# A change to a kernel

A Trainium2 kernel in raw Bass. Each change is traced through the code before it is run; then its result is given, and at the end why.

## The inputs

From the reference program:

~~~python
kernel_name = 'mk_adj_resnorm_d2_adj_r2_2d63a9'
~~~

The reference program's inputs, by name, type and shape:

~~~text
x: float32 [3327, 128]
adj: float32 [3327, 3327]
L0_gnn_W1: float32 [64, 128]
L0_gnn_W2: float32 [64, 64]
L0_gnn_W3: float32 [64, 128]
L0_gnn_U1: float32 [2, 128, 128]
L0_gnn_U2: float32 [2, 128, 128]
L0_gnn_ln_g: float32 [128]
L0_gnn_ln_b: float32 [128]
L1_gnn_gat_W: float32 [3, 128, 128]
L1_gnn_gat_a: float32 [3, 256, 1]
L1_gnn_edge_Wih: float32 [384, 128]
L1_gnn_edge_Whh: float32 [384, 128]
L1_gnn_edge_bih: float32 [384]
L1_gnn_edge_bhh: float32 [384]
L1_gnn_node_Wih: float32 [384, 128]
L1_gnn_node_Whh: float32 [384, 128]
L1_gnn_node_bih: float32 [384]
L1_gnn_node_bhh: float32 [384]
~~~

## The kernel

This version passes the check below. Parts that the changes do not touch are left out, as marked.

~~~python
from contextlib import ExitStack
import concourse.bass as bass
from concourse import mybir
F32 = mybir.dt.float32
I32 = mybir.dt.int32
BF16 = mybir.dt.bfloat16
ALU = mybir.AluOpType
ACT = mybir.ActivationFunctionType
AX = mybir.AxisListType
P = 128
NEG = -9.0e15
EPS = 1e-5
# ... lines 13 to 66 left out
class Search:
# ... lines 68 to 149 left out
        eng.tensor_tensor(both("cut"), both("value"), tau, ALU.max)
# ... lines 151 to 153 left out
            eng.scalar_tensor_tensor(self.hit[:, k, :], tops[k], one("cut", k), tops[k], ALU.is_gt, ALU.mult,
                                     accum_out=one("above", k))
            eng.scalar_tensor_tensor(self.cum[:, k, :], tops[k], one("cut", k), tops[k], ALU.is_ge, ALU.mult,
                                     accum_out=one("best", k))
# ... lines 158 to 175 left out
        step = FIRST_STEP
# ... lines 177 to 216 left out
        eng.tensor_tensor(all_of("cut"), all_of("value"), all_of("tau"), ALU.max)
# ... lines 218 to 220 left out
            eng.scalar_tensor_tensor(hit8[:, k, :], top8[:, k, :], one("cut", k), top8[:, k, :],
                                     ALU.is_gt, ALU.mult, accum_out=one("above", k))
# ... lines 223 to 238 left out
        cut = all_of("cut").unsqueeze(2).to_broadcast([P, tiles, 3])
# ... lines 240 to 289 left out
        eng.scalar_tensor_tensor(work, e, one("cut"), e, ALU.is_gt, ALU.mult, accum_out=one("above"))
        eng.tensor_scalar(one("r_was"), one("known"), 0.5, None, ALU.is_lt)
        eng.drain()
        eng.scalar_tensor_tensor(work, e, one("cut"), e, ALU.is_lt, ALU.mult, accum_out=one("r_below"))
# ... lines 294 to 305 left out
        step = FIRST_STEP
# ... lines 307 to 351 left out
        eng.tensor_scalar(self.step_levels[:, k, :], self.steps[:, k, :], one("cut"), None, ALU.mult)
# ... lines 353 to 367 left out
        eng.tensor_scalar(self.hits[:, :], self.index[:, :], self.one("cut", k), None, ALU.mult)
# ... lines 369 to 375 left out
        eng.tensor_scalar(self.drops[:, :], self.index[:, 0:8], self.one("cut", k), None, ALU.mult)
# ... lines 377 to 389 left out
    def select(self, eng, k, e_pad, kind, flag, regs, both_ways):
# ... lines 391 to 445 left out
def layer0(nc, d, dims, H, ident):
# ... lines 447 to 458 left out
    with ExitStack() as ctx:
# ... lines 460 to 561 left out
        with nc.Block() as block:
# ... lines 563 to 573 left out
                    with eng.Fori(0, PAIRS) as q:
                        for k in range(2):
                            eng.wait_ge(adj_free, seq(hop, q, k) + 1)
                            eng.dma_start(adj[k][:, :], d["adjT"][bass.ds((q * 2 + k) * P, P), :]).then_inc(adj_loaded[k], 16)
                eng.wait_ge(addedA, 2 * PAIRS)
                eng.wait_ge(addedR, UNITS)
            @block.gpsimd
            def _(eng):
                eng.sem_inc(hop_done, 2)
                eng.memset(ident[:, :], 0.0)
                for k in (0, 2):
                    eng.memset(XR[k][:, :, P:P + 1], 1.0)
                eng.drain()
                eng.affine_select(out=ident[:, :], in_=ident[:, :], compare_op=ALU.not_equal, fill=1.0,
                                  base=0, pattern=[[-1, P]], channel_multiplier=1)
                eng.drain()
                eng.sem_inc(consts, 1)
                eng.wait_ge(loaded, 16 * N_LOADS)
                for step in range(2):
                    eng.wait_ge(lg_free, 2 + step * STEP_CH + PROJ)
                    def give_q(p, k):
                        eng.wait_ge(qs_free, seq(step, p, k) + 1)
                        eng.tensor_copy(qs[k][0:DA, :], qT[:, bass.ds((p * 2 + k) * P, P)])
                        eng.drain()
                        eng.sem_inc(qs_ready, 1)
                    def give_attended(p):
                        if step == 0:
                            eng.wait_ge(xTA_ready, turn_of(step, p) + 1)
                            for k in range(2):
                                eng.tensor_copy(XR[1][:, bass.ds(p * 2 + k, 1), 0:P], rowA[k][:, :].unsqueeze(1))
                            eng.tensor_copy(XT[:, bass.ds(p * 2 * P, 2 * P)], xT[:, :, :].rearrange("p a n -> p (a n)"))
                        eng.wait_ge(zsA_ready, turn_of(step, p) + 2)
                        eng.tensor_tensor(H[:, bass.ds(p * 2, 2), :], H[:, bass.ds(p * 2, 2), :], zsA[:, :, :], ALU.add)
                        eng.drain()
                        eng.sem_inc(addedA, 1)
                    def scale_rows(u, s):
                        eng.wait_ge(inv_ready, u + 1)
                        for k in range(2):
                            eng.tensor_tensor(rawR[s][k][:, 0:P], rawR[s][k][:, 0:P],
                                              inv_sums[:, bass.ds(u * 2 + k, 1)].to_broadcast([P, P]), ALU.mult)
                        eng.drain()
                        eng.sem_inc(rowR_ready, 2)
                        for k in range(2):
                            eng.tensor_copy(XR[2][:, bass.ds(u * 2 + k, 1), 0:P], rawR[s][k][:, 0:P].unsqueeze(1))
                        eng.drain()
                        eng.sem_inc(hop_done, 1)
                    def add_rows(u, hop):
                        q = u - hop * PAIRS
                        eng.wait_ge(zsR_ready, u + 1)
                        eng.tensor_tensor(H[:, bass.ds(q * 2, 2), :], H[:, bass.ds(q * 2, 2), :], zsR[:, :, :], ALU.add)
                        eng.drain()
                        eng.sem_inc(addedR, 1)
                    def pair(p, b, rest):
                        if rest >= 2:
                            give_q(p + 2, 0)
                            give_q(p + 2, 1)
                        give_attended(p)
                    def pair_with_rows(p, b, rest, hop, next_hop):
                        if rest >= 2:
                            give_q(p + 2, 0)
                            give_q(p + 2, 1)
                        if at(p, PAIRS - 1):
                            give_attended(p)
                            for u, s in LATE:
                                add_rows(u, hop)
                        else:
                            for u, s in units_of(p, hop):
                                if hop == 0:
                                    scale_rows(u, s)
                                add_rows(u, hop)
                            give_attended(p)
                    def make_grid():
                        eng.memset(upto, 0.0)
                        eng.memset(ones, 1.0)
                        for k in range(2):
                            eng.memset(hot[k], 0.0)
                        for t in range(T):
                            eng.memset(XR[1][:, t, P:P + 1], float(t * P))
                        eng.drain()
                        eng.affine_select(out=upto, in_=upto, compare_op=ALU.is_gt, fill=1.0, base=0,
                                          pattern=[[-1, P]], channel_multiplier=1)
                        eng.drain()
                        eng.sem_inc(grid_ready, 1)
                    for p in range(2):
                        give_q(p, 0)
                        give_q(p, 1)
                    if step == 1:
                        make_grid()
                    if step == 0:
                        over_pairs(eng, pair, tail=3)
                    else:
                        over_pairs_with_rows(eng, pair_with_rows)
            @block.tensor
            def _(eng):
                eng.sem_inc(adj_free, 2)
                eng.sem_inc(qs_free, 2)
                eng.sem_inc(wT_free, 2)
                eng.wait_ge(loaded, 16 * N_LOADS)
                eng.wait_ge(consts, 1)
                eng.wait_ge(zeroed, 1)
                for step in range(2):
                    xa = XR[0] if step == 0 else XR[1]
                    def project(which, lhsT, rhs, c):
                        n = step * STEP_CH + which * NC + c
                        eng.wait_ge(lg_free, n + 1)
                        eng.matmul(lg[n % 2][0:DA, 0:rhs.shape[1]], lhsT, rhs, start=True, stop=True)\
                           .then_inc(lg_ready, 1)
                    def logit(p, k, c):
                        if c == 0 and at(p, PAIRS):
                            eng.wait_ge(taken_q_ready, 1)
                        elif c == 0:
                            eng.wait_ge(qs_ready, seq(step, p, k) + 1)
                        bank = chunk(step, 0, k, c) % 2
                        sl = cols(c, N)
                        eng.wait_ge(lg_free, chunk(step, p, k, c) + 1)
                        eng.matmul(lg[bank][:, 0:sl.stop - sl.start], qs[k][:, :], kT[:, sl],
                                   start=True, stop=True).then_inc(lg_ready, 1)
                        if c == NC - 1:
                            eng.drain()
                            eng.sem_inc(qs_free, 1)
                    def logits(p, k):
                        for c in range(NC):
                            logit(p, k, c)
                    def rows(u, hop):
                        xf = XR[0] if hop == 0 else XR[2]
                        for k in range(2):
                            eng.wait_ge(adj_loaded[k], (u + 1) * 16)
                            eng.wait_ge(accR_read, u * 2 + k + 1)
                            eng.matmul(accR[:, :], ident[:, :],
                                       xf[:, bass.ds((u - hop * PAIRS) * 2 + k, 1), :].rearrange("p a n -> p (a n)"),
                                       start=True, stop=False)
                            for j in range(T):
                                mm = eng.matmul(accR[:, :], adj[k][:, j * P:(j + 1) * P], xf[:, j, :],
                                                start=False, stop=(j == T - 1))
                            mm.then_inc(accR_ready, 1)
                            eng.drain()
                            eng.sem_inc(adj_free, 1)
                    def turn_rows(u, s):
                        eng.wait_ge(rowR_ready, u * 2 + 2)
                        for k in range(2):
                            mm = eng.transpose(xt[:, k, :], rawR[s][k][:, 0:P], ident[:, :])
                        mm.then_inc(xtR_ready, 1)
                    def update_rows(u, hop):
                        eng.wait_ge(xTR_ready, u + 1)
                        for k in range(2):
                            mm = eng.matmul(zp[:, k, :], xT[:, k, :], UT[:, 0, hop, :], start=True, stop=True)
                        mm.then_inc(zR_ready, 1)
                    def turn_flags(p):
                        eng.wait_ge(flags_ready, turn_of(step, p) + 1)
                        eng.wait_ge(rowA_ready, seq(step, p, 0) + 1)
                        for k in range(1 if at(p, PAIRS) else 2):
                            mm = eng.transpose(flagT[:, k, :], find.flags[:, k:k + 1], ident[:, :])
                        if step == 1 and not at(p, PAIRS):
                            eng.matmul(slots, ones, find.counts[:, 1, :], start=True, stop=False)
                            mm = eng.matmul(slots, upto, find.counts[:, 0, :], start=False, stop=True)
                        mm.then_inc(flagT_ready, 1)
                    def make_grid():
                        eng.wait_ge(grid_ready, 1)
                        eng.matmul(small_bank[:, 0:P], ones, upto, start=True, stop=True)
                        eng.matmul(small_bank[:, P:P + 1], upto, ones[:, 0:1], start=True, stop=True)\
                           .then_inc(grid_made, 1)
                        eng.wait_ge(grid_copied, 1)
                        eng.matmul(taken, hot[0], XR[0][:, 0, :], start=True, stop=False)
                    def take_rows(p):
                        eng.wait_ge(slots_ready, p + 1)
                        for k in range(2):
                            mm = eng.matmul(taken, hot[k],
                                            XR[1][:, bass.ds(p * 2 + k, 1), :].rearrange("p a n -> p (a n)"),
                                            start=False, stop=at(p, PAIRS - 1) and k == 1)
                        mm.then_inc(taken_ready, 1)
                    def project_taken():
# ... lines 745 to 800 left out
                        eng.wait_ge(zsA_ready, turn_of(step, p) + 1)
                        for k in range(2):
                            mm = eng.transpose(xt[:, k, :], rowA[k][:, :], ident[:, :])
                        mm.then_inc(xtA_ready, 1)
                    def update(p):
                        eng.wait_ge(xTA_ready, turn_of(step, p) + 1)
                        for k in range(2):
                            mm = eng.matmul(zp[:, k, :], xT[:, k, :], UT[:, 1, step, :], start=True, stop=True)
                        mm.then_inc(zA_ready, 1)
                    def pair(p, b, rest):
                        for c in range(NC - 2):
                            attend_part(p, b, 0, c)
                        if rest >= 2:
                            logit(p + 2, 0, 0)
                            logit(p + 2, 0, 1)
                        for c in range(NC - 2, NC + 1):
                            attend_part(p, b, 0, c)
                        attend_part(p, b, 1, 0)
                        for c in range(1, NC - 1):
                            attend_part(p, b, 1, c)
                            if rest >= 2 and c + 1 < NC:
                                logit(p + 2, 0, c + 1)
                        for c in range(NC - 1, NC + 1):
                            attend_part(p, b, 1, c)
                        if rest >= 2:
                            logit(p + 2, 1, 0)
                        if rest:
                            turn_flags(p + 1)
                        if rest >= 2:
                            for c in range(1, NC):
                                logit(p + 2, 1, c)
                        turn_attended(p)
                        update(p)
                    def update_all_rows(units, hop):
                        for u, s in units:
                            eng.wait_ge(zsR_ready, u)
                            turn_rows(u, s)
                            update_rows(u, hop)
                    def pair_with_rows(p, b, rest, hop, next_hop):
                        take_rows(p)
                        if at(p, PAIRS - 1):
                            project_taken()
                            logits(PAIRS, 0)
                        attend(p, b, 0)
                        attend(p, b, 1)
                        if rest >= 2:
                            logits(p + 2, 0)
                        if rest:
                            turn_flags(p + 1)
                        if rest >= 2:
                            logits(p + 2, 1)
                        eng.wait_ge(zsA_ready, turn_of(step, p) + 1)
                        if rest:
                            update_all_rows(units_of(p, hop), hop)
                            eng.wait_ge(zsR_ready, units_of(p, hop)[-1][0] + 1)
                        turn_attended(p)
                        update(p)
                        if next_hop == 1:
                            eng.wait_ge(hop_done, PAIRS + 2)
                        if next_hop is not None:
                            for u, s in units_of(p + 1, next_hop):
                                rows(u, next_hop)
                    def late_rows():
                        rows(LATE[0][0], 1)
                        rows(LATE[1][0], 1)
                        eng.wait_ge(zsA_ready, turn_of(step, PAIRS - 1) + 2)
                        update_all_rows(LATE[0:1], 1)
                        rows(LATE[2][0], 1)
                        update_all_rows(LATE[1:3], 1)
                        eng.wait_ge(zsR_ready, UNITS)
                    eng.wait_ge(addedA, step * PAIRS)
                    for c in range(NC):
                        project(0, W1T[:, :], XT[:, cols(c)], c)
                    for c in range(NC):
                        eng.wait_ge(lg_free, 2 + step * STEP_CH + c + 1)
                        project(1, W2T[:, :], h1[:, cols(c)], c)
                    for c in range(NC):
                        project(2, W3T[:, :], XT[:, cols(c)], c)
                    eng.wait_ge(lg_free, 2 + step * STEP_CH + PROJ)
                    for p in range(2):
                        logits(p, 0)
                        logits(p, 1)
                    if step == 0:
                        turn_flags(0)
                        over_pairs(eng, pair, tail=3)
                    else:
                        make_grid()
                        for u, s in units_of(0, 0):
                            rows(u, 0)
                        turn_flags(0)
                        over_pairs_with_rows(eng, pair_with_rows)
                        late_rows()
                        turn_flags(PAIRS)
                        attend(PAIRS, 1, 0)
                        update_taken()
                        place_taken()
            @block.scalar
            def _(eng):
                eng.sem_inc(lg_free, 2)
                eng.sem_inc(rowA_ready, 1)
                eng.sem_inc(accR_read, 1)
                eng.sem_inc(zsA_ready, 1)
                for step in range(2):
                    def project(which, dst, c):
                        n = step * STEP_CH + which * NC + c
                        eng.wait_ge(lg_ready, n + 1)
                        sl = cols(c)
                        eng.activation(dst[:, sl], lg[n % 2][0:DA, 0:sl.stop - sl.start], ACT.Copy)\
                           .then_inc(lg_free, 1)
                    def copy_logit(p, b, k, c):
                        sl = cols(c, N)
                        eng.wait_ge(lg_ready, chunk(step, p, k, c) + 1)
                        eng.activation(e[b][k][:, sl], lg[chunk(step, 0, k, c) % 2][:, 0:sl.stop - sl.start],
                                       ACT.Copy).then_inc(lg_free, 1)
                    def copy_logits(p, b, k):
                        for c in range(NC):
                            copy_logit(p, b, k, c)
                    def exps(p, b, k):
                        eng.wait_ge(negmax_ready, seq(step, p, k) + 1)
                        eng.activation(e[b][k][:, 0:N], e[b][k][:, 0:N], ACT.Exp, bias=negmax[k],
                                       accum_out=total[k])
                    def exp_tops(p):
                        eng.wait_ge(tops_ready, turn_of(step, p) + 1)
                        if at(p, PAIRS):
                            tops = find.fine[:, :, :].rearrange("p a b -> p (a b)")
                            eng.activation(tops, tops, ACT.Exp, bias=negmax[0])
                        for k in range(0 if at(p, PAIRS) else 2):
                            tops = (find.sorted[:, k, :] if step == 0 else
                                    find.cand[k][:, 0:SEGS[1], :].rearrange("p a b -> p (a b)"))
                            eng.activation(tops, tops, ACT.Exp, bias=negmax[k])
                        eng.drain()
                        eng.sem_inc(e_ready, 1)
                    def copy_rows(u, s, hop):
                        if hop == 0:
                            eng.wait_ge(hop_done, u + 1)
                        for k in range(2):
                            eng.wait_ge(accR_ready, u * 2 + k + 1)
                            if hop == 0:
                                eng.activation(rawR[s][k][:, :], accR[:, :], ACT.Copy).then_inc(accR_read, 1)
                            else:
                                eng.activation(rawR[s][k][:, 0:P], accR[:, 0:P], ACT.Copy,
                                               scale=inv_sums[:, bass.ds((u - PAIRS) * 2 + k, 1)])\
                                   .then_inc(accR_read, 1)
                        if hop:
                            eng.drain()
                            eng.sem_inc(rowR_ready, 2)
                    def copy_turned_rows(u):
                        eng.wait_ge(xtR_ready, u + 1)
                        eng.activation(xT[:, :, :], xt, ACT.Copy).then_inc(xTR_ready, 1)
                    def copy_update_rows(u):
                        eng.wait_ge(zR_ready, u + 1)
                        eng.wait_ge(addedR, u)
                        eng.activation(zsR[:, :, :], zp, ACT.Copy).then_inc(zsR_ready, 1)
                    def copy_weights(p, k, c):
                        n = seq(step, p, k) * NC + c
                        sl = cols(c)
                        eng.wait_ge(tr_ready, n + 1)
                        eng.wait_ge(wT_free, n + 1)
                        eng.activation(wT[(k * NC + c) % 2][:, 0:sl.stop - sl.start],
                                       tr[(k * NC + c) % 2][:, 0:sl.stop - sl.start],
                                       ACT.Copy).then_inc(wT_ready, 1)
                    def copy_row(p, b, k):
                        if k == 0:
                            eng.wait_ge(addedA, turn_of(step, p))
                        eng.wait_ge(accA_ready, seq(step, p, k) + 1)
                        eng.activation(rowA[k][:, :], accA[:, :], ACT.Copy, scale=inv_kept[b][k])\
                           .then_inc(rowA_ready, 1)
                    def copy_attended(p, b, k):
                        for c in range(NC):
# ... lines 970 to 977 left out
                    def pair(p, b, rest):
                        for c in range(NC - 2):
                            copy_weights(p, 0, c)
                        if rest:
                            exps(p + 1, 1 - b, 0)
                        for c in range(NC - 2, NC):
                            copy_weights(p, 0, c)
                        copy_row(p, b, 0)
                        for c in range(NC):
                            copy_weights(p, 1, c)
                            if rest and c == 2:
                                exps(p + 1, 1 - b, 1)
                            if rest and c == 3:
                                exp_tops(p + 1)
                            if c == NC - 1:
                                copy_row(p, b, 1)
                            if rest >= 2:
                                copy_logit(p + 2, b, 0, c)
                        if rest >= 2:
                            copy_logits(p + 2, b, 1)
                        copy_turned_attended(p)
                        copy_update(p)
                    def copy_grid():
                        eng.wait_ge(grid_made, 1)
                        eng.activation(grid, small_bank[:, 0:P + 1], ACT.Copy).then_inc(grid_copied, 1)
                    def copy_taken():
                        eng.wait_ge(taken_ready, PAIRS)
                        eng.activation(taken_rows, taken, ACT.Copy).then_inc(taken_copied, 1)
                        eng.wait_ge(taken_turned, 1)
                        eng.activation(taken_T, xt[:, 0, :], ACT.Copy).then_inc(taken_T_ready, 1)
                        eng.wait_ge(taken_h1_made, 1)
                        eng.activation(taken_h1, zp[0:DA, 0, :], ACT.Copy).then_inc(taken_h1_ready, 1)
                        eng.wait_ge(taken_q_made, 1)
                        eng.wait_ge(qs_free, seq(step, PAIRS, 0) + 1)
                        eng.activation(qs[0][0:DA, :], zp[0:DA, 1, :], ACT.Copy).then_inc(taken_q_ready, 1)
                    def copy_updated_rows(units):
                        for u, s in units:
                            copy_turned_rows(u)
                            copy_update_rows(u)
                    def exps_of(p, b):
                        exps(p, b, 0)
                        exps(p, b, 1)
                        exp_tops(p)
                    def pair_with_rows(p, b, rest, hop, next_hop):
                        if at(p, PAIRS - 1):
                            copy_taken()
                            copy_logits(PAIRS, 1, 0)
                        copy_attended(p, b, 0)
                        for c in range(NC):
                            copy_weights(p, 1, c)
                            if at(p, PAIRS - 1) and c == 4:
                                exps(PAIRS, 1, 0)
                                exp_tops(PAIRS)
                        copy_row(p, b, 1)
                        if rest >= 2:
                            copy_logits(p + 2, b, 0)
                            copy_logits(p + 2, b, 1)
                        if rest:
                            copy_updated_rows(units_of(p, hop))
                        copy_turned_attended(p)
                        copy_update(p)
                        if next_hop is not None:
                            units = units_of(p + 1, next_hop)
                            copy_rows(*units[0], next_hop)
                        if rest >= 2:
                            exps_of(p + 2, b)
                        if next_hop is not None:
                            for u, s in units[1:]:
                                copy_rows(u, s, next_hop)
                    def copy_late_rows():
                        copy_rows(*LATE[0], 1)
                        copy_rows(*LATE[1], 1)
                        copy_updated_rows(LATE[0:1])
                        copy_rows(*LATE[2], 1)
                        copy_updated_rows(LATE[1:3])
                    def copy_updated_taken():
                        eng.wait_ge(xtA_ready, turn_of(step, PAIRS) + 1)
                        eng.activation(xT[:, 0, :], xt[:, 0, :], ACT.Copy).then_inc(xTA_ready, 1)
                        eng.wait_ge(zA_ready, turn_of(step, PAIRS) + 1)
                        eng.activation(zsA[:, 0, :], zp[:, 0, :], ACT.Copy).then_inc(zsA_ready, 1)
                    for which, dst in enumerate((h1, qT, kT[0:DA, :])):
                        for c in range(NC):
                            project(which, dst, c)
                    for k in range(2):
                        copy_logits(0, 0, k)
                    for k in range(2):
                        exps(0, 0, k)
                    exp_tops(0)
                    for k in range(2):
                        copy_logits(1, 1, k)
                    if step == 0:
                        over_pairs(eng, pair, tail=3)
                    else:
                        copy_grid()
                        copy_rows(0, 0, 0)
                        exps_of(1, 1)
                        copy_rows(1, 1, 0)
                        over_pairs_with_rows(eng, pair_with_rows)
                        copy_late_rows()
                        copy_attended(PAIRS, 1, 0)
                        copy_updated_taken()
            @block.vector
            def _(eng):
                flag = eng.alloc_register("round_flag")
                kinds = [eng.alloc_register(f"tile_flag{k}") for k in range(2)]
                regs = [eng.alloc_register(f"group_flag{q}") for q in range(4)]
                eng.memset(kT[DA:P, :], 0.0)
                for k in range(2):
                    eng.memset(qs[k][DA:P, :], 0.0)
                find.set_constants(eng)
                for tile in e[0] + e[1]:
                    eng.memset(tile[:, N:NP + 8], 0.0)
                eng.drain()
                eng.sem_inc(zeroed, 1)
                for step in range(2):
                    def tops(p, b, k):
                        eng.wait_ge(lg_free, 2 + chunk(step, p, k, NC - 1) + 1)
                        eng.memset(gate[:, :], 0.0)
                        segment_tops(eng, e[b][k][:, 0:N], N, find.cand[k], SEG[step])
                        eng.drain()
                        eng.tensor_reduce(rowmax[k], find.cand[k][:, 0:SEGS[step], 0], AX.X, ALU.max)
                        eng.drain()
                        eng.tensor_scalar(negmax[k], rowmax[k], -1.0, None, ALU.mult).then_inc(negmax_ready, 1)
                    def give_tops():
                        if step == 0:
                            find.sort_tops(eng, SEGS[0])
                        eng.drain()
                        eng.sem_inc(tops_ready, 1)
                    def search(p):
                        eng.wait_ge(e_ready, turn_of(step, p) + 1)
                        eng.memset(gate[:, :], 0.0)
                        if step == 0:
                            find.solve_sorted(eng)
                        else:
                            find.solve_halving(eng, [find.cand[k][:, 0:SEGS[1], :].rearrange("p a b -> p (a b)")
                                                     for k in range(2)], HALVINGS)
                            find.end(eng, True, spills=True)
                        eng.sem_inc(flags_ready, 1)
                    def assign_slots(p):
                        eng.wait_ge(flagT_ready, turn_of(step, p) + 1)
                        spilled, base = find.both("spilled"), find.counts[:, 1, 0:1]
                        eng.tensor_reduce(find.flag_top[:, :], flagT, AX.X, ALU.max)
                        eng.tensor_scalar(find.both("over_full"), slots[:, 2:4], float(P), None, ALU.is_gt)
                        eng.drain()
                        eng.scalar_tensor_tensor(find.flag_int[:, :], find.both("over_full")[0:1, :], float(OPEN),
                                                 find.flag_top[:, :], ALU.mult, ALU.add)
                        eng.scalar_tensor_tensor(spilled, find.both("over_full"), 0.5, find.counts[:, 0, 0:2],
                                                 ALU.is_lt, ALU.mult)
                        eng.drain()
                        for k in range(2):
                            eng.reg_load(kinds[k], find.flag_int[0:1, k:k + 1])
                        eng.scalar_tensor_tensor(find.both("cut_eff"), spilled, NEVER, find.both("cut_eff"),
                                                 ALU.mult, ALU.max)
                        eng.tensor_tensor(find.both("slot"), slots[:, 0:2], spilled, ALU.mult)
                        eng.scalar_tensor_tensor(base, spilled[:, 0:1], base, spilled[:, 1:2], ALU.add, ALU.add)
                        eng.drain()
                        eng.wait_ge(taken_ready, p)
                        for k in range(2):
                            eng.tensor_scalar(hot[k], slot_no, find.one("slot", k), None, ALU.is_equal)
                        eng.drain()
                        eng.sem_inc(slots_ready, 1)
                    def read_flags(p):
                        eng.wait_ge(flagT_ready, turn_of(step, p) + 1)
                        eng.tensor_reduce(find.flag_int[:, :], flagT[:, :, :], AX.X, ALU.max)
                        eng.drain()
                        for k in range(2):
                            eng.reg_load(kinds[k], find.flag_int[0:1, k:k + 1])
                    def select(p, b, k):
                        find.select(eng, k, e[b][k][:, :], kinds[k], flag, regs, step == 1)
                        if step == 1:
                            eng.tensor_tensor(kept[k], kept[k], find.one("blank" if at(p, PAIRS) else "spilled", k),
                                              ALU.add)
                            eng.drain()
                        eng.reciprocal(inv_kept[b][k], kept[k]).then_inc(w_ready, 1)
                    def invert_sums(u, s):
                        for k in range(2):
                            eng.wait_ge(accR_read, u * 2 + k + 2)
                            inv = eng.reciprocal(inv_sums[:, bass.ds(u * 2 + k, 1)], rawR[s][k][:, P:P + 1])
                        inv.then_inc(inv_ready, 1)
                    def pair(p, b, rest):
                        search(p)
                        read_flags(p)
                        select(p, b, 0)
                        if rest:
                            tops(p + 1, 1 - b, 0)
                        select(p, b, 1)
                        if rest:
                            tops(p + 1, 1 - b, 1)
                            give_tops()
                    def pair_with_rows(p, b, rest, hop, next_hop):
                        search(p)
                        if rest:
                            tops(p + 1, 1 - b, 0)
                            tops(p + 1, 1 - b, 1)
                            give_tops()
                        assign_slots(p)
                        select(p, b, 0)
                        select(p, b, 1)
                        if hop == 0:
                            for u, s in units_of(p, hop):
                                invert_sums(u, s)
                    def number_rows():
                        eng.wait_ge(grid_copied, 1)
                        eng.tensor_scalar(XR[1][:, :, P], XR[1][:, :, P], row_no, None, ALU.add)
                    def find_homes():
                        eng.wait_ge(taken_copied, 1)
                        row_of_slot = find.row_of_slot[:, :]
                        eng.tensor_copy(row_of_slot, taken_rows[:, P:P + 1])
                        eng.drain()
                        eng.tensor_scalar(row_in_tile, XR[1][:, :, P], row_no, row_of_slot, ALU.subtract, ALU.subtract)
                        eng.tensor_scalar(find.one("blank", 0), row_of_slot, 0.5, None, ALU.is_lt)
                        eng.drain()
                        eng.tensor_scalar(row_in_tile, row_in_tile, -1.0, None, ALU.mult)
                        eng.drain()
                        eng.wait_ge(tr_ready, seq(step, PAIRS - 1, 0) * NC)
                        for t in range(T):
                            eng.tensor_scalar(home[:, t * P:(t + 1) * P], slot_no, row_in_tile[:, t:t + 1], None,
                                              ALU.is_equal)
                        eng.drain()
                        eng.sem_inc(home_ready, 1)
                    def taken_batch():
                        eng.wait_ge(lg_free, 2 + chunk(step, PAIRS, 0, NC - 1) + 1)
                        eng.memset(gate[:, :], 0.0)
                        segment_tops(eng, e[1][0][:, 0:N], N, find.fine, FINE_SEG)
                        eng.drain()
                        eng.tensor_reduce(rowmax[0], find.fine[:, :, 0], AX.X, ALU.max)
                        eng.drain()
                        eng.tensor_scalar(negmax[0], rowmax[0], -1.0, None, ALU.mult).then_inc(negmax_ready, 1)
                        eng.drain()
                        eng.sem_inc(tops_ready, 1)
                        find_homes()
                        eng.wait_ge(e_ready, turn_of(step, PAIRS) + 1)
                        eng.memset(gate[:, :], 0.0)
                        find.solve_halving(eng, [find.fine[:, :, :].rearrange("p a b -> p (a b)")], FINE_HALVINGS)
                        find.end(eng, True, tiles=1)
                        eng.tensor_scalar(find.one("open", 0), find.one("blank", 0), 0.5, None, ALU.is_lt)
                        eng.drain()
                        eng.tensor_tensor(find.flags[:, 0:1], find.flags[:, 0:1], find.one("open", 0), ALU.mult)
                        eng.drain()
                        eng.sem_inc(flags_ready, 1)
                        eng.wait_ge(flagT_ready, turn_of(step, PAIRS) + 1)
                        eng.tensor_reduce(find.flag_int[:, 0:1], flagT[:, 0, :], AX.X, ALU.max)
                        eng.drain()
                        eng.reg_load(kinds[0], find.flag_int[0:1, 0:1])
                        select(PAIRS, 1, 0)
                        eng.wait_ge(addedA, 2 * PAIRS)
                        eng.wait_ge(addedR, UNITS)
                        for c in range(NC):
                            eng.wait_ge(placed, c + 1)
                            own = H[:, c * 4:min(c * 4 + 4, T), :].rearrange("p a n -> p (a n)")
                            eng.tensor_tensor(own, own, place_banks[c % 4][:, 0:own.shape[1]], ALU.add)\
                               .then_inc(placed_read, 1)
                    tops(0, 0, 0)
                    tops(0, 0, 1)
                    give_tops()
                    if step == 0:
                        over_pairs(eng, pair)
                    else:
                        number_rows()
                        over_pairs_with_rows(eng, pair_with_rows, ahead=0)
                        taken_batch()
def normalize_and_sum(nc, d, dims, H, ident, diag, epm, negs):
    N, NP, T = dims
    HEADS = 3
    BUFS = 4
    HALF = T // 2
    NC = -(-T // 4)
    with ExitStack() as ctx:
        sb, ps, sem = scope(nc, ctx)
        X = sb("ln_x", [P, T, P])
        gain = sb("ln_gain", [P, P])
        shift = sb("ln_bias", [P, P])
        sq = sb("ln_sq", [P, T, P])
        total, negmean = sb("ln_total", [P, T]), sb("ln_negmean", [P, T])
        var, rstd = sb("ln_var", [P, T]), sb("ln_rstd", [P, T])
        hT = sb("hT", [P, NP])
        nsT = sb("nsT", [P, NP])
        adj = [sb(f"g_adj{i}", [P, NP]) for i in range(BUFS)]
        pos = [sb(f"pos{i}", [P, NP], BF16) for i in range(2)]
# ... lines 1257 to 1491 left out
def attention(nc, d, dims, H, ident, epm, negs):
# ... lines 1493 to 1501 left out
    with ExitStack() as ctx:
# ... lines 1503 to 1557 left out
        with nc.Block() as block:
# ... lines 1559 to 1664 left out
            def _(eng):
# ... lines 1666 to 1679 left out
                def copy_rows(p, n):
                    eng.wait_ge(acc_ready, seq(p, n) + 1)
                    eng.wait_ge(inv_ready, seq(p, n) + 1)
                    eng.activation(rows[:, :], acc[:, :], ACT.Copy, scale=inv[order[n][1]][:, :])\
                       .then_inc(rows_ready, 1)
# ... lines 1685 to 1697 left out
                def pair(p, first, last):
                    for n in range(len(order)):
                        before = None if first and n == 0 else (p, n - 1) if n else (p - 1, len(order) - 1)
                        if before is not None:
                            copy_rows(*before)
# ... lines 1703 to 1709 left out
                copy_rows(PAIRS - 1, len(order) - 1)
# ... lines 1711 to 2020 left out
~~~

## The check

Each version is built for the chip and then run in the instruction-level simulator with its race detector on. The run must end, and the outputs must be finite and agree with the reference within bounds. A version can fail by a data race, a semaphore race, a deadlock, NaN or inf, wrong values, a read of memory that it has not written, or a refusal by the build. The simulator fills memory that was never written with NaN and refuses most reads of bytes that still belong to an earlier tile. The race detector takes semaphore waits and drains, with what follows from them, as order. Queue order serves between TensorE's matmuls and transposes, except in the row-tile case below; on another engine it does not order a compute instruction's write after an earlier compute instruction's read, whatever the distance. It also counts as data races, when nothing orders them, two engines on one PSUM bank and 32-partition quadrant, reads included; two matmuls from different row tiles of one tiling mode into one bank and quadrant; and two Pool instructions in which different Q7 cores both read or both write the same 16 partitions, the cores being counted from each operand's start partition. A wait on an engine's compute instruction covers its earlier compute instructions. Most reads of SBUF or PSUM bytes last written under another tensor's name are refused, padding included.

## Change 1, to the kernel above

~~~diff
--- before.py
+++ after.py
@@ -1168,10 +1168,11 @@
                         search(p)
                         if rest:
                             tops(p + 1, 1 - b, 0)
+                        assign_slots(p)
+                        select(p, b, 0)
+                        if rest:
                             tops(p + 1, 1 - b, 1)
                             give_tops()
-                        assign_slots(p)
-                        select(p, b, 0)
                         select(p, b, 1)
                         if hop == 0:
                             for u, s in units_of(p, hop):
~~~

### Trace

1. The single hunk, in the vector engine's `pair_with_rows` (used only when `step == 1`):
   - `assign_slots(p)` and `select(p, b, 0)` move up, between `tops(p + 1, 1 - b, 0)` and `tops(p + 1, 1 - b, 1)`.
   - `tops(p + 1, 1 - b, 1)` and `give_tops()` now follow them, under a second `if rest:`.
   - `select(p, b, 1)` and `invert_sums` keep their place.
   - Touched: semaphores `flagT_ready`, `taken_ready`, `slots_ready`, `w_ready`, `lg_free`, `negmax_ready`, `tops_ready`; buffers `find.cand[1]`, `rowmax[1]`, `negmax[1]`, `gate`, `hot`, `kinds`. No shape or allocation changes.

2. Waits that now stand before the second `tops`. `assign_slots(p)` starts with `eng.wait_ge(flagT_ready, turn_of(step, p) + 1)` and later has `eng.wait_ge(taken_ready, p)`. So `negmax_ready` for row tile (p+1, 1) and `tops_ready` for p+1 now come after tensor's `turn_flags(p)` and, for p > 0, `take_rows(p - 1)`. The question for each trip: does tensor need anything that scalar does only after receiving those two counts?

3. Middle trip, p = 5.
   - Scalar asks for the tops of pair 6 in its own trip 4, through `exps_of(p + 2, b)`, after `copy_rows(*units[0], next_hop)`.
   - Tensor's trip 4 runs `take_rows(4)`, the attends, `logits(6, 0)`, `turn_flags(5)`, `logits(6, 1)`, and only afterwards `rows(u, next_hop)`.
   - `turn_flags(5)` wants `flags_ready` from `search(5)`, already past on vector, and `rowA_ready` through pair 4, which scalar gives in `copy_row(4, b, 1)` before its `exps_of(6, ...)`.
   - `taken_ready >= 5` comes from `take_rows(4)`, at the head of tensor's trip 4, whose `slots_ready >= 5` was given by vector's trip 4.
   - No cycle on this trip.

4. Last trip: `rest` is 0, so neither `tops` runs and the order is `search`, `assign_slots`, `select`, `select`, as before. This trip is unaltered.

5. First trip, p = 0. Before its loop, tensor runs `make_grid()`, then `for u, s in units_of(0, 0): rows(u, 0)`, then `turn_flags(0)`. Scalar runs `copy_grid()`, `copy_rows(0, 0, 0)`, `exps_of(1, 1)`, `copy_rows(1, 1, 0)`. The body of `units_of` is left out. It must give units 0 and 1 here: scalar copies unit 1 before entering its loop, and tensor's first `attend` needs scalar's loop to copy weights, so a later `rows(1, 0)` would have blocked the passing code.

6. Counting `accR_read`. Scalar starts it at 1.
   - `rows(0, 0)` waits for 1 and 2; `copy_rows(0, 0, 0)` raises it to 3.
   - `rows(1, 0)` with k = 0 waits for `1 * 2 + 0 + 1` = 3, which is met.
   - With k = 1 it waits for 4. The fourth count comes from `copy_rows(1, 1, 0)` at k = 0, queued behind `exps_of(1, 1)`.
   - Tensor therefore cannot reach `turn_flags(0)` until scalar has finished `exps_of(1, 1)`.

7. What `exps_of(1, 1)` needs: `exps(1, 1, 0)`, `exps(1, 1, 1)` and `exp_tops(1)`, that is `negmax_ready` for (1, 0) and (1, 1), then `tops_ready` for turn 1. The first comes from vector's `tops(1, 1, 0)`, still early. The second and third come from `tops(1, 1, 1)` and `give_tops()`, now behind `assign_slots(0)`.

8. Can `assign_slots(0)` get past its wait on counts left from step 0? It asks for `turn_of(1, 0) + 1`, and `turn_flags` increments once per turn, so the needed increment is step 1's `turn_flags(0)` itself. The cycle stands:
   - vector waits on `flagT_ready` from tensor;
   - tensor, in `rows(1, 0)` at k = 1, waits on `accR_read >= 4` from scalar;
   - scalar, in `exps(1, 1, 1)`, waits on `negmax_ready` from vector.

   The removed order broke it, because both `tops` of pair 1 and `give_tops()` needed no `turn_flags(0)`.

9. Other places, briefly. `tops` rewrites `cand[1]` and `gate` after `search(p)` has ended, as before. `select(p, b, 0)` works on `e[b][0]`, while the second `tops` reads `e[1 - b][1]`, so those tiles do not meet. The inside of `find.select` is left out, so its scratch cannot be compared with `gate`; any race there would arise after the blocked wait.

10. Weighing: the cycle depends on queue order and counts alone, holds on every schedule, and is met at vector's first trip of step 1. The expected outcome is a hang with three engines waiting on one another.

Verdict before the run: it deadlocks (chance of passing: 3 in 100).

### Result

The version deadlocked.

~~~text
DeadlockException: Deadlock detected!
simulate(): machine quiescent with 46 timeline(s) still parked — deadlock:
  core 0 I-11963: parked on SemWait { wait: SyncWait { sync_type: semaphore, id: 114, ant_name: Some("l0_flagT_ready"), wait_mode: sem_ge_reg, wait_value: None, wait_reg: Some("DVE_tmp_11759") }, receive_overhead_ns: 7 }
  core 0 I-2253: parked on SemWait { wait: SyncWait { sync_type: semaphore, id: 142, ant_name: Some("l0_accR_read"), wait_mode: sem_ge_imm, wait_value: Some(4), wait_reg: None }, receive_overhead_ns: 29 }
[cut]
~~~

## Trying a fix

Steps 6 to 8 of the trace found this fault. The vector engine's `l0_flagT_ready` register wait is the one in `assign_slots(0)`, and the `l0_accR_read` wait for 4 is `rows(1, 0)` at `k = 1`. A repair has to give `turn_flags(0)` ahead of those rows.

~~~diff
--- before.py
+++ after.py
@@ -886,7 +886,7 @@
                     else:
                         make_grid()
+                        turn_flags(0)
                         for u, s in units_of(0, 0):
                             rows(u, 0)
-                        turn_flags(0)
                         over_pairs_with_rows(eng, pair_with_rows)
                         late_rows()
~~~

`turn_flags(0)` needs only `search(0)` and the old `rowA_ready` count, so `assign_slots(0)` passes and the second `tops` releases scalar. `make_grid()` still precedes it, so `hot[0]` and `small_bank` stay guarded. The first rows may now overlap vector's reads of `flagT` and `slots`, as rows do in later trips. The left-out `find.select` could bring a scratch race between the two `tops`, but step 0 alternates them likewise. Chance of passing: 88 in 100.

The patched version passed the check.

The run confirms that moving `turn_flags(0)` ahead of the first rows cures the deadlock and lets the interleaved `tops` and `select` pass; the patched version was not run on a chip. The vector order of change 1 stays whole. Given up is the chance for those first rows to be issued ahead of `turn_flags(0)`. Scalar's `copy_rows(1, 1, 0)`, moved before `exps_of(1, 1)`, is another place to mend by the code, not run. It would let tensor finish `rows(1, 0)` and reach `turn_flags(0)` in its old place, so the sentence above that a repair has to give `turn_flags(0)` ahead of those rows is too strict. The forecast guessed at the left-out `find.select`.

## Why change 1 failed

The deciding rule is in the code: each queue is in order and a wait blocks what follows. Before the change, vector's early pair of `tops` and `give_tops()` protected the prologue, because scalar's `exps_of(1, 1)` was served without `turn_flags(0)`. A chip would hang too, since the Trainium skill's page on debugging hangs lists unsatisfiable semaphore waits as a cause.

The trace in hindsight. The trace's verdict was right. Step 6 decided it with its count of 3 against the needed 4, and steps 7 and 8 close the ring.

Step 5 rested on the left-out `units_of` and `attend`, inferring that unit 1 is issued before the loop. The printed `wait_value: Some(4)` as an immediate bears that out, since it fits `rows(1, 0)` at k = 1. Step 8 rested on the left-out `turn_of`; the parked wait agrees with it.

The doubt in step 9 about scratch inside `find.select` could not be settled by the first run, which stopped earlier. The patched version keeps `select(p, b, 0)` between the two `tops` and passes, so the check found no race there.

To carry over. When a wait on another engine is moved ahead of increments on a queue, follow the prologue before the loop as well as a middle trip, counting each semaphore's initial increments, to see whether the awaited engine is itself held by a consumer of the delayed increments.
